# A change to a kernel

A Trainium2 kernel in raw Bass. Each change is traced through the code before it is run; then its result is given, and at the end why.

## The inputs

From the reference program:

~~~python
kernel_name = 'mk_hybrid_d1_jaxref_r8_f1d7cb'
~~~

The reference program's inputs, by name, type and shape:

~~~text
L0_attn_a_hidden_states: float32 [1, 2048, 256]
L0_attn_a_Wq: float32 [256, 384]
L0_attn_a_Wk: float32 [256, 384]
L0_attn_a_Wv: float32 [256, 384]
L0_attn_a_Wa: float32 [256, 6]
L0_attn_a_Wb: float32 [256, 6]
L0_attn_a_Wg: float32 [256, 384]
L0_attn_a_Wo: float32 [384, 256]
L0_attn_a_conv_q: float32 [384, 4]
L0_attn_a_conv_k: float32 [384, 4]
L0_attn_a_conv_v: float32 [384, 4]
L0_attn_a_rms_w: float32 [64]
L0_attn_b_Wq: float32 [256, 256]
L0_attn_b_Wkv: float32 [256, 64]
L0_attn_b_Wk: float32 [64, 256]
L0_attn_b_Wv: float32 [64, 256]
L0_attn_b_Wo: float32 [256, 256]
L0_ffn_gate_up_proj: float32 [8, 352, 256]
L0_ffn_down_proj: float32 [8, 256, 176]
L0_ffn_router_w: float32 [8, 256]
~~~

## The kernel

This version passes the check below. Parts that the changes do not touch are left out, as marked.

~~~python
from contextlib import ExitStack
import numpy as np
import concourse.bass as bass
from concourse import mybir
P = 128
F32 = mybir.dt.float32
F32R = mybir.dt.float32r
BF16 = mybir.dt.bfloat16
I32 = mybir.dt.int32
U32 = mybir.dt.uint32
ALU = mybir.AluOpType
ACT = mybir.ActivationFunctionType
AX = mybir.AxisListType
T, D = 2048, 256
KD = D // P
CH = 512
NCH = T // CH
TPC = CH // P
PAD = 4
EPS = 1e-5
HA, HV, TAPS = 6, 64, 4
UNITS = 2
VT, GT = 3, 3
NE, FH = 8, 176
# ... lines 25 to 36 left out
def before(it, k=1, n=1):
    return it * n + k
def build(nc, t, out):
    ctx = ExitStack()
    with ctx:
        def sb(name, shape, dt=F32):
            return ctx.enter_context(nc.sbuf_tensor(name, shape, dt))
# ... lines 44 to 52 left out
        xTf = sb("xTf", [P, KD, 2, CH])
# ... lines 54 to 60 left out
        bank = [ctx.enter_context(nc.psum_tensor(f"bank{i}", [P, 2, CH], F32)) for i in range(4)]
# ... lines 62 to 67 left out
        class Tail:
            def __init__(self, ph, base=0):
# ... lines 70 to 78 left out
                self.xT_ready = early_sem(f"xT{ph}")
# ... lines 80 to 117 left out
        def tail_act(act, tl, it):
            act.wait_ge(tl.xT_ready, now(it + tl.turn0))
            act.activation(xTh[:, :, bass.ds(it * CH + tl.base, CH)], psY[:], ACT.Copy).then_inc(tl.xh_ready, 1)
        def tail_rows_act(act, tl, it):
            act.wait_ge(tl.xT_ready, now(it + tl.turn0))
            act.activation(xTf[:, :, it % 2], psY[:], ACT.Copy).then_inc(tl.xh_ready, 1)
        t0 = Tail(0, base=PAD)
        m = Routed(nc, ctx, t, sem, xTf)
        tl = Tail("N")
        recurrence(nc, t, x, xn, xTh, xTl, xTf, yT, psY, bank, t0, tl, credit, tail_stats_dve, tail_xn_dve, tail_split_dve,
# ... lines 128 to 132 left out
        common = (x, xn, xTh, xTl, xTf, stats, meanvar, vareps, rstd, minus_half, bank, sem)
# ... lines 134 to 141 left out
def recurrence(nc, t, x, xn, xTh, xTl, xTf, yT, psY, bank, t0, tl, credit, tail_stats_dve, tail_xn_dve, tail_split_dve,
               tail_pool, tail_pe, tail_act, tail_rows_act, osem, ident, minus_half, m, consts_in, x_chunk):
    ctx = ExitStack()
    with ctx:
        def sb(name, shape, dt=F32):
            return ctx.enter_context(nc.sbuf_tensor(name, shape, dt))
# ... lines 148 to 198 left out
        scale_loads = [(wk_raw, t["wk"].rearrange("(k p) m -> p k m", p=P)),
                       (wq_raw, t["wq"].rearrange("(k p) m -> p k m", p=P)),
                       (freq, t["freq"].broadcast_to([P, F]))]
        angle_loads = [(ck_raw, t["ck"].rearrange("(o j) m -> o j m", o=1).broadcast_to([P, TAPS, F])),
                       (cq_raw, t["cq"].rearrange("(o j) m -> o j m", o=1).broadcast_to([P, TAPS, F]))]
# ... lines 204 to 244 left out
        LOGITS = slice(2 * NE * TPC, 3 * NE * TPC)
        NRMS = UNITS
        with nc.Block() as block:
            @block.sync
            def _(sp):
# ... lines 250 to 255 left out
                for dst, src in scale_loads:
                    sp.dma_start(dst, src).then_inc(scale_in, 16)
                for dst, src in angle_loads:
                    sp.dma_start(dst, src).then_inc(angle_in, 16)
                rows(1)
                for dst, src in value_loads:
                    sp.dma_start(dst, src).then_inc(value_in, 16)
                for dst, src in gate_loads:
                    sp.dma_start(dst, src).then_inc(gate_in, 16)
# ... lines 265 to 271 left out
            def _(pe):
# ... lines 273 to 288 left out
                def project(it, dst, wh, wl, c0, c1):
                    n = 0
                    for k in range(KD):
                        cols = bass.ds(it * CH + PAD, CH)
                        for wt, xx in ((wh, xTh), (wl, xTh), (wh, xTl)):
                            last = pe.matmul(dst, wt[:, k, c0:c1], xx[:, k, cols],
# ... lines 295 to 332 left out
                def rms_spread(it, u):
                    pe.wait_ge(rms_ready, now(it, u + 1, NRMS))
                    heads = (4, 5, 4, 5) if u else (0, 1, 2, 3)
                    for i in range(TPC):
                        for j, h in enumerate(heads):
                            last = pe.matmul(psF[32 * j:32 * (j + 1), u, i * P:(i + 1) * P],
                                             rms[:, i * HA + h:i * HA + h + 1].broadcast_to([P, 32]), ident[:],
# ... lines 340 to 381 left out
                def routed_logits(it):
# ... lines 383 to 385 left out
                    pe_logits(pe, m, xTf, it, psB[:, 0, LOGITS])
                for it in range(NCH):
# ... lines 388 to 407 left out
                    if ahead:
# ... lines 409 to 413 left out
                        if it > 0:
                            pe.wait_ge(m.route, routed(0, it - 1, COPIED))
# ... lines 416 to 425 left out
            def _(act):
# ... lines 427 to 434 left out
                def sigmoids(it):
# ... lines 436 to 440 left out
                    act.activation(sgh[:], sg[:], ACT.Copy).then_inc(sgh_ready, 1)
                def values_out(it):
                    act.wait_ge(halo_done, before(it))
                    for i in range(VT):
                        act.wait_ge(vg_ready, now(it, i + 1, NVG))
                        act.activation(vraw[:, i, PAD:PAD + CH], psV[:, i % 2], ACT.Copy).then_inc(vg_out, 1)
# ... lines 447 to 469 left out
                def angle_weights(u):
                    act.wait_ge(folded, 7 + u)
                    act.activation(wfh[:, :, :, u * P:(u + 1) * P], kq[:, :, :, u * P:(u + 1) * P], ACT.Copy).then_inc(wfh_done, 1)
                angle_weights(0)
                act.wait_ge(value_in, 16 * len(value_loads))
                act.activation(wvh[:], wv_raw, ACT.Copy).then_inc(wvh_done, 1)
                angle_weights(1)
                act.wait_ge(gate_in, 16 * len(gate_loads))
                act.activation(wgh[:], wg_raw, ACT.Copy).then_inc(wgh_done, 1)
# ... lines 479 to 486 left out
                for it in range(NCH):
# ... lines 488 to 501 left out
                    if it > 0:
                        act_counts(act, m, 0, it - 1, psB[:, 0])
# ... lines 504 to 509 left out
            def _(pool):
# ... lines 511 to 516 left out
                for dst, taps_of, src in ((kq, ck_raw, wk_raw), (qq, cq_raw, wq_raw)):
                    for k in range(KD):
                        pool.tensor_tensor(dst[:, k, :, P:2 * P], taps_of[:, :, P:2 * P],
                                           src[:, k, P:2 * P].unsqueeze(1).broadcast_to([P, TAPS, P]), ALU.mult).then_inc(unit1_folded, 1)
# ... lines 521 to 560 left out
            def _(dve):
# ... lines 562 to 583 left out
                def scaled():
                    dve.wait_ge(scale_in, 16 * len(scale_loads))
                    by_k = freq.unsqueeze(1).broadcast_to([P, KD, F])
                    dve.tensor_tensor(wk_raw, wk_raw, by_k, ALU.mult).then_inc(folded, 1)
                    dve.tensor_tensor(wq_raw, wq_raw, by_k, ALU.mult).then_inc(folded, 1)
                def fold(u):
                    cols = slice(u * P, (u + 1) * P)
                    if u == 0:
                        dve.wait_ge(folded, 2)
                        dve.wait_ge(angle_in, 16 * len(angle_loads))
                        for dst, taps_of, src in ((kq, ck_raw, wk_raw), (qq, cq_raw, wq_raw)):
                            for k in range(KD):
                                dve.tensor_tensor(dst[:, k, :, cols], taps_of[:, :, cols],
                                                  src[:, k, cols].unsqueeze(1).broadcast_to([P, TAPS, P]), ALU.mult).then_inc(folded, 1)
# ... lines 598 to 612 left out
                def gate_weights_low():
                    dve.wait_ge(wgh_done, 1)
                    dve.tensor_tensor(wgl[:], wg_raw, wgh[:].bitcast(F32), ALU.subtract).then_inc(wgl_done, 1)
                    dve.tensor_tensor(wof[:], wo_raw, rmsw[:].unsqueeze(2).broadcast_to([P, GT, D]), ALU.mult).then_inc(wgl_done, 1)
                def taps(it, j):
                    for i in range(VT):
                        src = vraw[:, i, PAD - TAPS + 1 + j:PAD - TAPS + 1 + j + CH]
                        if j == 0:
                            dve.wait_ge(vg_out, now(it, i + 1, NVG))
                            dve.tensor_scalar(vconv[:, i], src, convv[:, i, 0:1], None, ALU.mult)\
                               .then_inc(tap_done, 1)
                        else:
                            dve.wait_ge(tap_done, now(it, (j - 1) * VT + i + 1, NTAP))
                            dve.scalar_tensor_tensor(vconv[:, i], src, convv[:, i, j:j + 1], vconv[:, i],
# ... lines 627 to 629 left out
                def rotate(it):
                    dve.wait_ge(tap_done, now(it, NTAP, NTAP))
                    dve.wait_ge(sin_ready, now(it))
                    cos01 = whole[:, 0].unsqueeze(1).broadcast_to([P, 2, CH])
# ... lines 634 to 643 left out
                def write_scaled(it):
                    dve.wait_ge(rot_done, now(it, 8, NROT))
                    dve.wait_ge(beta_ready, now(it))
                    beta01 = psB[:, 0].unsqueeze(1).broadcast_to([P, 2, CH])
# ... lines 648 to 661 left out
                def outputs(it, u):
# ... lines 663 to 668 left out
                    dve.tensor_tensor(sq[:, 0:2], gate[:, 0:2], psF[:, 0].unsqueeze(1).broadcast_to([P, 2, CH]), ALU.mult)\
# ... lines 670 to 698 left out
                for it in range(NCH):
# ... lines 700 to 717 left out
                    if it > 0:
                        group = Routing(dve, m, 0, it - 1)
                        group.take(psB[:, 0, LOGITS])
                        group.compare()
                        group.choose()
# ... lines 723 to 726 left out
                    if it > 0:
                        group.counts_taken()
                        group.slots()
                        group.difference()
                        group.payload(xn)
# ... lines 732 to 738 left out
                table.tiles()
                table.experts()
                tail_xn_dve(dve, tl, NCH - 1)
                table.rows()
class Routed:
    def __init__(self, nc, octx, t, sem, xTf):
        def sb(name, shape, dt=F32):
            return octx.enter_context(nc.sbuf_tensor("f_" + name, shape, dt))
        self.gu = sb("wgu", [P, KD, NE * 2 * FH])
        self.wd_in_dram, self.wgu_in_dram = t["wd"], t["wgu"]
        self.down = ExitStack()
        self.lower = sb("lower", [P, NE * NE])
        self.tri, self.ones = sb("tri", [P, P], BF16), sb("ones", [P, P], BF16)
        self.tile_index = sb("tile", [P, PART[1]])
        self.first_row = sb("first", [P, NE])
# ... lines 754 to 760 stand in the diff
        self.both = sb("both", [P, NE, TPC], BF16)
        self.prod = sb("prod", [P, 2, NE, TPC])
        self.lv = sb("lv", [P, 2, TPC])
        self.diff = sb("diff", [P, TPC])
        self.ones8 = sb("ones8", [P, NE * TPC])
        self.counts = sb("counts", [P, COUNTS])
        self.next = sb("next", [P, NE])
        self.half = sb("half", [P, 1])
        self.slot = sb("slot", [P, NE, TPC])
        self.slotf = sb("slotf", [P, 2, TPC])
        self.slots = sb("slots", [P, NGRP, 2, TPC], U32)
        self.cnt, self.tiles_e, self.ends, self.done, self.weight = (
            sb(n, [P, NE]) for n in ("cnt", "tiles", "ends", "done", "weight"))
        self.past, self.pastw = (c[:].rearrange("p t n -> p (t n)")[:, 0:PART[1] * NE].rearrange("p (n e) -> p n e", e=NE)
                                 for c in (self.cmp1, self.cmp2))
# ... lines 776 to 782 left out
        self.lg_ready, self.pre_ready = sem("f_lg"), sem("f_pre")
        self.route, self.tanh_done, self.th_done = sem("f_route"), sem("f_tanh"), sem("f_th_done")
# ... lines 785 to 787 left out
    def load(self, sp, t, wfl_done):
        sp.dma_start(self.r_raw[:], t["wr"].rearrange("(k p) m -> p k m", p=P)).then_inc(self.small_in, 16)
        sp.dma_start(self.t_raw[:], t["tri"]).then_inc(self.small_in, 16)
        sp.dma_start(self.lower[:], t["lower"].broadcast_to([P, NE * NE])).then_inc(self.small_in, 16)
        sp.dma_start(self.tile_index[:], t["tile"].broadcast_to([P, PART[1]])).then_inc(self.small_in, 16)
        sp.dma_start(self.first_row[:], t["first"].broadcast_to([P, NE])).then_inc(self.small_in, 16)
# ... lines 794 to 797 left out
        for q in range(FILLS):
            part = self.xs[q * NE * T // FILLS:(q + 1) * NE * T // FILLS].rearrange("(t p) d -> p t d", p=P)
            sp.dma_start(part, self.zero.unsqueeze(1).broadcast_to([P, NE * T // FILLS // P, XW])).then_inc(self.filled, 16)
# ... lines 801 to 825 left out
NGRP = T // P // TPC
# ... lines 827 to 830 left out
TAKEN, RANKED, COPIED, SLOTS_KNOWN, DIFF_KNOWN, PAYLOAD = 1, 9, 10, 15, 18, 20
# ... lines 832 to 834 left out
TURN_STEPS = NGRP * PAYLOAD + sum(TABLE_STEPS)
def steps_of(kind, i):
    return PAYLOAD if kind == "g" else TABLE_STEPS[i]
def known(turn, kind, i, n):
    earlier = ORDER[:ORDER.index((kind, i))]
    return turn * TURN_STEPS + sum(steps_of(*part) for part in earlier) + n
def routed(turn, g, n):
    return known(turn, "g", g, n)
def table_known(turn, part):
    return known(turn, "t", part, TABLE_STEPS[part])
def group_no(turn, g):
    return turn * NGRP + g
def tile_no(turn, j):
    return turn * NG + j
def uses(n, i, ring):
    return (n - 1 - i) // ring + 1 if n > i else 0
def pe_logits(pe, m, xT, g, dst):
    for i in range(TPC):
# ... lines 853 to 858 stand in the diff
    pe.matmul(dst[:, 0:NE * TPC], m.tri[:], chosen, start=True, stop=False, skip_group_check=True)
    ranks = dst[:, 0:NE * TPC].rearrange("p (e i) -> p e i", e=NE)
    for n in range(1, TPC):
        pe.matmul(ranks[:, :, n:TPC], m.ones[:], m.both[:, :, 0:TPC - n], start=False, stop=n == TPC - 1, skip_group_check=True)
    for i in range(TPC):
        mm = pe.matmul(dst[:, NE * TPC:COUNTS], m.ones[:], m.both[:, :, i], start=i == 0, stop=i == TPC - 1, skip_group_check=True)
    mm.then_inc(m.pre_ready, 1)
def act_counts(act, m, turn, g, src):
    act.wait_ge(m.pre_ready, group_no(turn, g) + 1)
    act.activation(m.counts[:], src[:, 0:COUNTS], ACT.Copy).then_inc(m.route, 1)
# ... lines 869 to 874 stand in the diff
        self.dve.wait_ge(self.m.route, routed(self.turn, self.g, self.n))
# ... lines 876 to 887 stand in the diff
        self.step(dve.tensor_tensor(m.cmp2[:].rearrange("p t (e j) -> p t e j", e=NE), by_j, by_e, ALU.is_gt))
        self.step(dve.tensor_tensor(m.cmp1[:], m.cmp1[:], m.cmp2[:], ALU.max))
    def choose(self):
        dve, m = self.dve, self.m
        by_expert = m.rank[:].rearrange("p t e -> p e t")
        self.step(dve.tensor_reduce(m.rank[:], m.cmp1[:].rearrange("p t (e j) -> p t e j", e=NE), AX.X, ALU.add))
        self.step(dve.tensor_scalar(m.both[:], by_expert, 1.5, None, ALU.is_lt))
        self.step(dve.tensor_scalar(m.pick[:, 0], by_expert, 0.0, None, ALU.is_equal))
        self.step(dve.tensor_scalar(m.pick[:, 1], by_expert, 1.0, None, ALU.is_equal))
        assert self.n == RANKED
    def take_counts(self, src):
        dve, m = self.dve, self.m
        dve.wait_ge(m.pre_ready, group_no(self.turn, self.g) + 1)
        self.step(dve.tensor_copy(m.counts[:], src[:, 0:COUNTS]))
        assert self.n == COPIED
    def counts_taken(self):
        self.n += 1
        self.dve.wait_ge(self.m.route, routed(self.turn, self.g, self.n))
        assert self.n == COPIED
    def slots(self):
        dve, m = self.dve, self.m
        ranks = m.counts[:, 0:NE * TPC].rearrange("p (e i) -> p e i", e=NE)
        self.step(dve.tensor_tensor(m.slot[:], ranks, m.next[:].unsqueeze(2).broadcast_to([P, NE, TPC]), ALU.add))
        self.step(dve.tensor_tensor(m.prod[:], m.pick[:], m.slot[:].unsqueeze(1).broadcast_to([P, 2, NE, TPC]), ALU.mult))
        self.step(dve.tensor_reduce(m.slotf[:], m.prod[:].rearrange("p c e i -> p c i e"), AX.X, ALU.add))
        self.step(dve.tensor_copy(m.slots[:, self.g], m.slotf[:]))
        self.step(dve.tensor_tensor(m.next[:], m.next[:], m.counts[:, NE * TPC:COUNTS], ALU.add))
# ... lines 915 to 921 stand in the diff
        assert self.n == DIFF_KNOWN
    def payload(self, xn):
        dve, m, mine = self.dve, self.m, slice(self.g * TPC, (self.g + 1) * TPC)
        if self.turn and self.g == 0:
            dve.tensor_scalar(xn[:, :, X_TOKEN], m.token[:], 2.0 * T, None, ALU.add)
        self.step(dve.tensor_tensor(m.prod[:, 0], m.pick[:, 0], m.first_row[:].unsqueeze(2).broadcast_to([P, NE, TPC]), ALU.mult))
        self.step(dve.tensor_reduce(xn[:, mine, X_EXPERT], m.prod[:, 0].rearrange("p e i -> p i e"), AX.X, ALU.add))
        assert self.n == PAYLOAD
class Table:
    def __init__(self, dve, m, turn, part):
        self.dve, self.m, self.turn, self.part, self.n = dve, m, turn, part, 0
    def step(self, ins):
        self.n += 1
        ins.then_inc(self.m.route, 1)
        self.dve.wait_ge(self.m.route, known(self.turn, "t", self.part, self.n))
# ... lines 937 to 948 left out
    def experts(self):
# ... lines 950 to 952 left out
        self.step(dve.tensor_tensor(m.past[:, 0:n], m.tile_index[:, 0:n].unsqueeze(2).broadcast_to([P, n, NE]),
                                    m.ends[:].unsqueeze(1).broadcast_to([P, n, NE]), ALU.is_ge))
        self.step(dve.tensor_reduce(m.index[:, 0:n], m.past[:, 0:n], AX.X, ALU.add))
        self.step(dve.tensor_tensor(m.pastw[:, 0:n], m.past[:, 0:n], w[:].unsqueeze(1).broadcast_to([P, n, NE]), ALU.mult))
        self.step(dve.tensor_reduce(m.begun[:, 0:n], m.pastw[:, 0:n], AX.X, ALU.add))
    def rows(self):
# ... lines 959 to 970 left out
        assert self.n == TABLE_STEPS[self.part]
X_SHARE, X_TANH, X_TOKEN, X_EXPERT = range(D, D + 4)
NOWHERE = 2.0 ** 20
def act_tanh(act, m, xn, turn, g):
    act.wait_ge(m.route, routed(turn, g, DIFF_KNOWN))
    act.activation(xn[:, g * TPC:(g + 1) * TPC, X_TANH], m.diff[:], ACT.Tanh, scale=0.5).then_inc(m.tanh_done, 1)
    act.wait_ge(m.tanh_done, group_no(turn, g) + 1)
    act.activation(xn[:, g * TPC:(g + 1) * TPC, X_SHARE], xn[:, g * TPC:(g + 1) * TPC, X_TANH], ACT.Identity, bias=m.half[:, 0:1], scale=-0.5)\
       .then_inc(m.th_done, 1)
def pool_scatter(pool, m, xn, turn, g, i, c):
    if i == 0 and c == 0:
        pool.wait_ge(m.filled, 16 * FILLS)
        pool.wait_ge(m.route, routed(turn, g, PAYLOAD))
        pool.wait_ge(m.th_done, group_no(turn, g) + 1)
# ... lines 985 to 987 left out
def experts(nc, m, x, xn, xTh, xTl, xTf, stats, meanvar, vareps, rstd, minus_half, bank, osem, sems, ident, last, lead=None,
# ... lines 989 to 994 left out
    turn = int(last)
    g3 = NGRP - 1
# ... lines 997 to 1001 left out
    with ctx:
        def sb(name, shape, dt=F32):
            return ctx.enter_context(nc.sbuf_tensor(f"f{turn + 1}_{name}", shape, dt))
# ... lines 1005 to 1013 left out
        BR = NGRP if last else 2
# ... lines 1015 to 1026 left out
        back_in = [[sem(f"back_in{g}{e}") for e in range(2)] for g in range(NGRP)]
        mix_done, x_new = sem("mix"), sem("x_new")
        st_done, mv_done, ve_done, rstd_done, off_done, mean_done = sem("st"), sem("mv"), sem("ve"), sem("rstd"), sem("off"), sem("mean")
        xn_done, xT_done, xh_done, xl_done = sem("xn"), sem("xT"), sem("xh"), sem("xl")
# ... lines 1031 to 1035 left out
        with nc.Block() as block:
            @block.sync
            def _(sp):
                def load(j):
                    g = tiles(j)
                    if j == 0:
                        sp.wait_ge(m.route, table_known(turn, 0))
                        sp.wait_ge(m.sent, 16 * 2 * TPC * group_no(turn, g3))
                    if j == G0:
                        sp.wait_ge(m.route, table_known(turn, 1))
                        sp.wait_ge(m.sent, 16 * 2 * TPC * group_no(turn, NGRP))
# ... lines 1047 to 1051 left out
                def bring(g):
# ... lines 1053 to 1055 left out
                    for e, taken in enumerate((x_new, mix_done)):
                        if g >= BR:
                            sp.wait_ge(taken, group_no(turn, g - BR) + 1)
# ... lines 1059 to 1066 left out
                for g in range(NGRP):
# ... lines 1068 to 1070 left out
                if last:
                    for g in range(NGRP):
                        sp.wait_ge(mix_done, group_no(turn, g) + 1)
                        sp.dma_start(out[g * TPC * P:(g + 1) * TPC * P].rearrange("(b p) d -> p b d", p=P),
                                     xgrp(g).rearrange("p (b d) -> p b d", d=D)).then_inc(stored, 16)
                    sp.wait_ge(stored, 16 * NGRP)
            @block.gpsimd
            def _(pool):
# ... lines 1079 to 1104 left out
                for g in range(NGRP):
# ... lines 1106 to 1108 left out
                if not last:
                    deviation(NGRP - 1)
            @block.tensor
            def _(pe):
# ... lines 1113 to 1120 left out
                def gate_up(j):
                    g = tiles(j)
                    if j == G0:
                        pe.wait_ge(m.route, table_known(turn, 1))
# ... lines 1125 to 1163 left out
                pe_logits(pe, m, xTf, g3, psZ)
# ... lines 1165 to 1188 left out
            def _(act):
                def x_out(j):
# ... lines 1191 to 1194 left out
                    act.activation(xt[:, g % 2], psX[:, 0:D], ACT.Copy).then_inc(xt_done, 1)
# ... lines 1196 to 1201 left out
                def y_copy(j):
# ... lines 1203 to 1207 left out
                    act.activation(yout[:, g % YB], psY[:, g % 2, 0:D], ACT.Copy, scale=share[:, g % AR:g % AR + 1])\
# ... lines 1209 to 1214 left out
                def unit_high(g):
                    act.wait_ge(xT_done, g + 1)
                    act.activation(xTh[:, :, g * CH:(g + 1) * CH], psU[:], ACT.Copy).then_inc(xh_done, 1)
# ... lines 1218 to 1242 left out
            def _(dve):
                def aim(j):
# ... lines 1245 to 1247 left out
                    if j == G0:
                        dve.wait_ge(m.route, table_known(turn, 1))
# ... lines 1250 to 1271 left out
                def second_rows(g):
                    dve.wait_ge(back_in[g][1], 16 * (turn + 1))
                    dve.wait_ge(x_new, group_no(turn, g) + 1)
                    dve.tensor_tensor(xgrp(g), xgrp(g), back[:, g % BR, 1].rearrange("p b d -> p (b d)"), ALU.add).then_inc(mix_done, 1)
                def unit_stats(g):
                    dve.wait_ge(mix_done, group_no(turn, g) + 1)
# ... lines 1278 to 1286 left out
                def unit_low(g):
                    dve.wait_ge(xh_done, g + 1)
                    dve.tensor_tensor(xTl[:, :, g * CH:(g + 1) * CH], psU[:], xTh[:, :, g * CH:(g + 1) * CH].bitcast(F32),
                                      ALU.subtract).then_inc(xl_done, 1)
                group, table = Routing(dve, m, turn, g3), Table(dve, m, turn, 1)
                group.take(psZ)
                group.compare()
                group.choose()
                for s in range(STEPS):
# ... lines 1296 to 1301 left out
                    if s == RANKS_AT:
                        group.take_counts(psZ[:, P:2 * P])
                        group.slots()
                    if s == RANKS_AT + 1:
                        group.difference()
                        group.payload(xn)
# ... lines 1308 to 1316 left out
                for g in range(NGRP):
# ... lines 1318 to 1328 left out
                if not last:
                    unit_low(NGRP - 1)
# ... lines 1331 to 1377 left out
def attention(nc, t, routing, x, xn, xTh, xTl, xTf, stats, meanvar, vareps, rstd, minus_half, bank, sem, ident):
    NB = T // P
    NHC = NB // 2
# ... lines 1381 to 1389 left out
    if True:
        def sb(name, shape, dt=F32):
            return ctx.enter_context(nc.sbuf_tensor("b_" + name, shape, dt))
# ... lines 1393 to 1400 left out
        maskf = xTf[:, 0, 0, 0:2 * P].rearrange("p (a c) -> p a c", a=2)
# ... lines 1402 to 1422 left out
        psO, psJ = bank[2][:, 0], bank[2][:, 1]
# ... lines 1424 to 1441 left out
        mt_ready, nmt_done, nm_in = sem("b_mt"), sem("b_nmt"), [sem("b_nm_in0"), sem("b_nm_in1")]
# ... lines 1443 to 1450 left out
        xn_done, xT_ready, xh_done = sem("b_xn"), sem("b_xT"), sem("b_xh")
        def quad(n, u):
            return NQUAD * n + u
        def halves(n):
            return 96 * (n // 2 + 1)
        def ring(n):
            return slice((n % RING) * P, (n % RING + 1) * P)
        def ring2(hc):
            return slice((2 * hc % RING) * P, (2 * hc % RING + 2) * P)
        def xblk(b):
            return x[:, b * D:(b + 1) * D]
        NSTEP = NQUAD + 1
        PERIODS = NB + 4
        PROJ = {}
        for hc in range(1, NHC):
            PROJ[2 * hc - 2, 0] = ("lat", hc)
            PROJ[2 * hc - 2, 2] = ("q", hc)
# ... lines 1468 to 1476 stand in the diff
        SEND = {at: (g, *SENDS[k]) for g, places in SEND.items() for k, at in enumerate(places)}
        def stack_q(sp, hc):
            sp.wait_ge(ql_done, hc + 1)
            if hc < RING // 2:
                sp.wait_ge(q_pads, 2 * (hc + 1))
            if hc >= 3:
                sp.wait_ge(t_ready, quad(2 * hc - 5, NQUAD))
            for half in range(2):
                for blk, src in enumerate((qh, ql, qh)):
                    rows = slice(64 * half + HD * blk, 64 * half + HD * blk + HD)
                    sp.dma_start(QS[rows, :, ring2(hc)].bitcast(F32),
                                 src[64 * half:64 * half + 64].bitcast(F32)).then_inc(q_in[hc % 2], 16)
        def stack_k(sp, hc):
            sp.wait_ge(kl_done, hc + 1)
            if hc < RING // 2:
# ... lines 1492 to 1494 left out
            for half in range(2):
                for blk, src in enumerate((kh, kh, kl)):
                    rows = slice(64 * half + HD * blk, 64 * half + HD * blk + HD)
                    sp.dma_start(KS[rows, :, ring2(hc)].bitcast(F32),
                                 src[64 * half:64 * half + 64].bitcast(F32)).then_inc(k_in[hc % 2], 16)
        def project(pe, dst, name, c0, c1, hc):
            n = 0
            for k in range(KD):
                for w, xx in ((wh, xTh), (wl, xTh), (wh, xTl)):
                    mm = pe.matmul(dst, w[name][:, k, c0:c1], xx[:, k, hc * 2 * P:(hc + 1) * 2 * P],
                                   start=n == 0, stop=n == 3 * KD - 1)
                    n += 1
            return mm
        def project_task(pe, what, hc):
            if what == "lat":
                if hc == 0:
                    pe.wait_ge(wl_done, 1)
                else:
                    pe.wait_ge(v_done, hc)
                if 2 * hc - 2 >= 5:
                    pe.wait_ge(xh_done, 2 * hc - 6)
                project(pe, psJ[0:LAT, 0:2 * P], "bkv", 0, LAT, hc).then_inc(lat_ready, 1)
            elif what == "q":
                if hc == 0:
                    pe.wait_ge(wl_done, 2)
# ... lines 1520 to 1527 stand in the diff
            elif what == "k":
                if hc == 0:
                    pe.wait_ge(wl_done, 3)
                pe.wait_ge(ql_done, hc + 1)
                if 2 * hc - 2 >= 4:
                    pe.wait_ge(xh_done, 2 * hc - 5)
                for g in range(KD):
                    for n, (w, z) in enumerate(((wh, lath), (wl, lath), (wh, latl))):
                        mm = pe.matmul(psJ[:, g * 2 * P:(g + 1) * 2 * P], w["bk"][:, g * P:(g + 1) * P], z[:],
                                       start=n == 0, stop=n == 2)
                mm.then_inc(k_ready, 1)
            else:
                if hc == 0:
                    pe.wait_ge(wl_done, 4)
                pe.wait_ge(kl_done, hc + 1)
                if hc >= 1:
                    pe.wait_ge(nmt_done, 2 * hc - 1)
                for j in range(2):
                    for n, (w, z) in enumerate(((wh, lath), (wl, lath), (wh, latl))):
                        mm = pe.matmul(psJ[:, j * D:(j + 1) * D], z[:, j * P:(j + 1) * P], w["bv"][:],
                                       start=n == 0, stop=n == 2)
                mm.then_inc(v_ready, 1)
        def high_task(act, what, hc):
            if what == "lat":
# ... lines 1552 to 1554 left out
                act.activation(lath[:], psJ[0:LAT, 0:2 * P], ACT.Copy).then_inc(lath_done, 1)
            elif what == "q":
# ... lines 1557 to 1559 left out
                act.activation(qh[:].rearrange("p k c -> p (k c)"), psJ, ACT.Copy).then_inc(qh_done, 1)
            elif what == "k":
# ... lines 1562 to 1564 left out
                act.activation(kh[:].rearrange("p k c -> p (k c)"), psJ, ACT.Copy).then_inc(kh_done, 1)
            else:
# ... lines 1567 to 1572 left out
                act.activation(V[:, r:r + 2, :, 0:HD],
                               psJ.rearrange("p (j h d) -> p j h d", j=2, d=HD), ACT.Copy).then_inc(v_done, 1)
        def low_task(dve, what, hc):
            if what == "lat":
                dve.wait_ge(lath_done, hc + 1)
                dve.tensor_tensor(latl[:], psJ[0:LAT, 0:2 * P], lath[:].bitcast(F32), ALU.subtract).then_inc(latl_done, 1)
            elif what == "q":
                dve.wait_ge(qh_done, hc + 1)
                dve.tensor_tensor(ql[:].rearrange("p k c -> p (k c)"), psJ,
                                  qh[:].rearrange("p k c -> p (k c)").bitcast(F32), ALU.subtract).then_inc(ql_done, 1)
            elif what == "k":
                dve.wait_ge(kh_done, hc + 1)
                dve.tensor_tensor(kl[:].rearrange("p k c -> p (k c)"), psJ,
# ... lines 1586 to 1602 left out
        pads = [(dst, r, hc, value, signal) for hc in range(RING // 2) for dst, value, signal in pads for r in (32, 96)]
        def pad(pool, i):
            dst, r, hc, value, signal = pads[i]
            pool.memset(dst[r:r + 32, :, ring2(hc)].bitcast(F32), value).then_inc(signal, 1)
# ... lines 1607 to 1609 left out
        def weights_high(act):
            for i, n in enumerate(shapes):
                act.wait_ge(w_in[n], 16)
                act.activation(wh[n][:], raw[n], ACT.Copy).then_inc(wh_done, 1)
# ... lines 1614 to 1618 left out
        def masks(dve):
# ... lines 1620 to 1626 left out
            dve.tensor_copy(eye8[:], ident[:, 0:PERSIST].unsqueeze(1).broadcast_to([P, HB // 2, PERSIST])).then_inc(masks_done, 1)
        lead = dict(load_weights=load_weights, stack_first=stack_first, pad=pad, pads=len(pads), padded=padded, weights_high=weights_high,
                    weights_low=weights_low, masks=masks, project=project_task, high=high_task, low=low_task)
    def periods():
# ... lines 1631 to 1638 left out
        with nc.Block() as block:
            @block.sync
            def _(sp):
                def max_rows(n):
                    sp.wait_ge(nmt_done, n + 1)
# ... lines 1644 to 1647 left out
                for n in range(PERIODS):
                    if 0 <= n - 1 < NB:
                        max_rows(n - 1)
                    hc = n // 2 + 1
                    if hc < NHC and n % 2 == 0:
                        stack_q(sp, hc)
                        stack_k(sp, hc)
                    if n == NB - 1:
                        sp.wait_ge(v_done, NHC)
                        for hc in (NHC - 2, NHC - 1):
# ... lines 1658 to 1662 left out
            def _(pool):
# ... lines 1664 to 1689 left out
                for n in range(PERIODS):
                    b = n - LEAD
                    for u in range(NSTEP):
                        if 0 <= b < NB and u >= 1:
# ... lines 1694 to 1696 left out
                        if u == 1 and 0 <= n - 4 < NB:
                            rstd_of(n - 4)
            @block.tensor
            def _(pe):
# ... lines 1701 to 1731 left out
                def scores_persist(n):
                    pe.wait_ge(m_done, quad(n, NQUAD))
                    if n == 1:
                        pe.wait_ge(kp_done, 2 * (NQUAD + 1))
                        pe.matmul(psS[:, 0, 0:2 * P], maskT[:, 1],
                                  eye[:, 0:PERSIST].unsqueeze(1).broadcast_to([P, HB, PERSIST]), start=True, stop=True)
# ... lines 1738 to 1804 left out
                def max_transposed(n):
                    pe.wait_ge(nm_done, n + 1)
                    if n % 2 == 1 and n // 2 + 2 <= NHC - 1:
                        pe.wait_ge(latl_done, n // 2 + 3)
                    elif n % 2 == 0 and n // 2 + 1 <= NHC - 1:
                        pe.wait_ge(kl_done, n // 2 + 2)
                    elif n >= 4:
                        pe.wait_ge(xh_done, n - 3)
                    pe.transpose(psJ[0:HB, 0:P], nm[:, n % 2], ident[:]).then_inc(mt_ready, 1)
# ... lines 1814 to 1820 left out
                def project_out(b):
                    pe.wait_ge(ol_done, b + 1)
                    if b == 0:
                        pe.wait_ge(wl_done, 5)
                    n = 0
                    for k in range(KD):
                        for oo, w in ((oTh, wh), (oTl, wh), (oTh, wl)):
                            mm = pe.matmul(psY[:, D:2 * D], oo[:, k], w["bo"][:, k], start=n == 0, stop=n == 3 * KD - 1)
                            n += 1
                    mm.then_inc(y_ready, 1)
                def tail_transposed(b):
                    pe.wait_ge(xn_done, b + 1)
                    if b > 0:
                        pe.wait_ge(xh_done, b)
                    hc = (b + 4) // 2 + 1 if b % 2 == 0 else (b + 5) // 2
                    if hc < NHC:
# ... lines 1837 to 1847 stand in the diff
                pe.wait_ge(masks_done, 3)
                for n in range(PERIODS):
                    b = n - LEAD
                    for u in range(NSTEP):
                        if u == 0 and 1 <= b < NB:
                            transposed_persist(b)
                        if n < NB and u < NQUAD:
                            scores(n, u)
                        if 0 <= b < NB and u > 0:
                            transposed(b, u - 1)
                        if u == 1 and 0 <= b < NB:
                            values_persist(b)
                        if u == 2 and 0 <= b < NB:
                            values(b, 0)
                        if u == 0 and 0 <= b - 1 < NB:
                            values(b - 1, NQUAD - 1)
                            if b >= 2:
                                project_out(b - 2)
                        if u == 0 and b - 1 == NB:
                            project_out(b - 2)
                        if u == 1 and 0 <= n - 3 < NB:
                            values_back(n - 3)
                        if u == 4 and 0 <= n - 4 < NB:
                            tail_transposed(n - 4)
                        if u == 4 and 1 <= n < NB:
                            scores_persist(n)
                        if u == 3 and 0 <= n - 3 < NB:
                            out_transposed(n - 3)
                        if u >= 3 and 0 <= b < NB:
                            values(b, u - 2)
                        if (n, u) in PROJ:
# ... lines 1879 to 1895 stand in the diff
                def expo(b, u):
                    act.wait_ge(t_ready, quad(b, u) + 1)
                    if quad(b, u) >= 2:
                        act.wait_ge(pv_done, quad(b, u) - 1)
                    dst = prob[:, quad(b, u) % 2]
                    if b == 0:
                        ins = act.activation(dst.rearrange("p h (i w k) -> p h i w k", i=2, w=2)[:, :, :, 1],
                                             own_t[:, :, :, 1], ACT.Exp, scale=SCALE)
                    else:
                        ins = act.activation(dst, psT[:], ACT.Exp, scale=SCALE)
                    ins.then_inc(e_done, 1)
                def expo_persist(b):
                    act.wait_ge(tp_ready, b)
                    act.wait_ge(vp_done, b)
                    act.activation(pp[:], psT[:, 0, 0:2 * P], ACT.Exp, scale=SCALE).then_inc(ep_done, 1)
                def values_out(b):
                    act.wait_ge(pv_done, quad(b, NQUAD))
                    if b > 0:
                        act.wait_ge(o_ready, b)
                    act.activation(OT[:], psO, ACT.Copy).then_inc(ot_done, 1)
                def max_out(n):
                    act.wait_ge(mt_ready, n + 1)
                    if n >= 2:
                        act.wait_ge(nm_in[n % 2], 32 * (n // 2))
                    act.activation(nmT[:, n % 2], psJ[0:HB, 0:P], ACT.Copy).then_inc(nmt_done, 1)
                def out_high(b):
                    act.wait_ge(oT_ready, b + 1)
                    if b > 0:
                        act.wait_ge(y_ready, b)
# ... lines 1925 to 1930 stand in the diff
                    b = n - LEAD
                    for u in range(NSTEP):
                        if 0 <= b < NB:
                            if u > 0:
                                expo(b, u - 1)
                            elif b >= 1:
                                expo_persist(b)
                        if u == 0 and 0 <= b - 1 < NB:
                            values_out(b - 1)
                        if u == 4 and 0 <= n - 4 < NB:
                            tail_high(n - 4)
                        if (n, u) in PROJ:
                            high_task(act, *PROJ[n, u])
                        if u == 1 and 0 <= n - 1 < NB:
# ... lines 1945 to 1950 stand in the diff
            def _(dve):
                def maxima(n, u):
                    dve.wait_ge(s_ready, quad(n, u) + 1)
                    if n > 0:
                        dve.copy_predicated(own_s[:, :, :, 1],
                                            later[:].unsqueeze(1).unsqueeze(1).broadcast_to([P, 2, 2, P]),
                                            own_s[:, :, :, 0]).then_inc(sel_done, 1)
                        dve.wait_ge(sel_done, quad(n - 1, u) + 1)
                    dve.tensor_reduce(mo[:, :, 2 * u:2 * u + 2], own_s[:, :, :, 1], AX.X, ALU.max).then_inc(m_done, 1)
                def maxima_persist(n):
                    if n >= 2:
                        dve.wait_ge(mt_ready, n - 1)
                    if n == 0:
                        dve.wait_ge(m_done, quad(0, NQUAD))
                        dve.tensor_scalar(nm[:, 0], mo[:].rearrange("p h s -> p (h s)"), -1.0, None, ALU.mult).then_inc(nm_done, 1)
# ... lines 1966 to 1973 left out
                def normalize(b):
# ... lines 1975 to 1979 left out
                    dve.tensor_tensor(on[:].rearrange("p (h d) -> p h d", d=HD), o_heads[:, :, 0:HD],
                                      rinv[:].unsqueeze(2).broadcast_to([P, HB, HD]), ALU.mult).then_inc(on_done, 1)
# ... lines 1982 to 2001 left out
                for n in range(PERIODS):
                    b = n - LEAD
                    for u in range(NSTEP):
                        if n < NB and u < NQUAD:
                            maxima(n, u)
                        if (n, u) in PROJ and u == 0:
                            low_task(dve, *PROJ[n, u])
                        if u == 1 and 0 <= n - 4 < NB:
                            add_and_stats(n - 4)
                        if u == 2:
                            if 0 <= n - 3 < NB:
                                normalize(n - 3)
                            if 0 <= n - 4 < NB:
                                tail_norm(n - 4)
                        if u == 3 and (n, 2) in PROJ:
                            low_task(dve, *PROJ[n, 2])
                        if u == 4:
                            if 0 <= n - 3 < NB:
                                out_low(n - 3)
                            if n < NB:
# ... lines 2022 to 2037 stand in the diff
                            table = Table(dve, m, 1, 0)
                            table.tiles()
                            table.experts()
                            table.rows()
        ctx.close()
    return lead, periods
def attention_inputs(a):
    g = lambda n: np.asarray(a["L0_attn_b_" + n])
    r, c = np.arange(P)[:, None], np.arange(P)[None, :]
    mask = np.stack([np.where(r > c, 0.0, MASKED), np.where(r <= c, 0.0, MASKED)], 1)
    order = np.arange(D).reshape(D // 64, 4, HD).transpose(0, 2, 1).reshape(-1)
    heads = [g_ * 8 + half * 4 + j for j in range(4) for g_ in range(2) for half in range(2)]
    byslot = np.concatenate([np.arange(h * HD, (h + 1) * HD) for h in heads])
    return {"bq": g("Wq")[:, order], "bkv": g("Wkv"), "bk": g("Wk")[:, order], "bv": g("Wv")[:, byslot],
            "bo": g("Wo")[byslot],
            "bmask": mask.astype(np.float32), "blater": (c > r).astype(np.int32)}
# ... lines 2054 to 2064 left out
~~~

## The check

Each version is built for the chip and then run in the instruction-level simulator with its race detector on. The run must end, and the outputs must be finite and agree with the reference within bounds. A version can fail by a data race, a semaphore race, a deadlock, NaN or inf, wrong values, a read of memory that it has not written, or a refusal by the build. The simulator fills memory that was never written with NaN and refuses most reads of bytes that still belong to an earlier tile.

## Change 1, to the kernel above

~~~diff
--- before.py
+++ after.py
@@ -754,7 +754,7 @@
         self.token = sb("token", [P, NGRP * TPC])
         self.zero = xTf[:, 0, 1, 0:XW]
         self.r_raw, self.t_raw = sb("wr_raw", [P, KD, NE]), sb("tri_raw", [P, P])
-        self.L = sb("L", [P, TPC, NE])
+        self.L = sb("L", [P, 2, TPC, NE])
         self.cmp1, self.cmp2 = sb("cmp1", [P, TPC, NE * NE]), sb("cmp2", [P, TPC, NE * NE])
         self.rank = sb("rank", [P, TPC, NE])
         self.pick = sb("pick", [P, 2, NE, TPC])
@@ -853,6 +853,21 @@
         for k in range(KD):
             mm = pe.matmul(dst[:, i * NE:(i + 1) * NE], xT[:, k, g % 2, i * P:(i + 1) * P], m.r_raw[:, k], start=k == 0, stop=k == KD - 1)
     mm.then_inc(m.lg_ready, 1)
+def pe_block_logits(pe, m, xT, b, dst):
+    for k in range(KD):
+        mm = pe.matmul(dst[:, 0:NE], xT[:, k, b // TPC % 2, b % TPC * P:(b % TPC + 1) * P], m.r_raw[:, k], start=k == 0, stop=k == KD - 1)
+    if b % TPC == TPC - 1:
+        mm.then_inc(m.lg_ready, 1)
+def act_block_logits(act, m, b, src):
+    g, i = b // TPC, b % TPC
+    if i == 0:
+        act.wait_ge(m.route, routed(1, max(g - 1, 0), 0))
+    if i < TPC - 1:
+        act.activation(m.L[:, g % 2, i], src[:, 0:NE], ACT.Copy)
+    else:
+        act.wait_ge(m.route, routed(1, g, 0))
+        act.wait_ge(m.lg_ready, group_no(1, g) + 1)
+        act.activation(m.L[:, g % 2, i], src[:, 0:NE], ACT.Copy).then_inc(m.route, 1)
 def pe_ranks(pe, m, turn, g, dst):
     pe.wait_ge(m.route, routed(turn, g, RANKED))
     chosen = m.both[:].rearrange("p e i -> p (e i)")
@@ -869,6 +884,11 @@
 class Routing:
     def __init__(self, dve, m, turn, g):
         self.dve, self.m, self.turn, self.g, self.n = dve, m, turn, g, 0
+        self.L = m.L[:, g % 2]
+    def logits_taken(self):
+        self.n += 1
+        self.dve.wait_ge(self.m.route, routed(self.turn, self.g, self.n))
+        assert self.n == TAKEN
     def step(self, ins):
         self.n += 1
         ins.then_inc(self.m.route, 1)
@@ -876,12 +896,12 @@
     def take(self, src):
         dve, m = self.dve, self.m
         dve.wait_ge(m.lg_ready, group_no(self.turn, self.g) + 1)
-        self.step(dve.tensor_copy(m.L[:], src[:, 0:TPC * NE].rearrange("p (t e) -> p t e", e=NE)))
+        self.step(dve.tensor_copy(self.L, src[:, 0:TPC * NE].rearrange("p (t e) -> p t e", e=NE)))
         assert self.n == TAKEN
     def compare(self):
         dve, m = self.dve, self.m
-        by_e = m.L[:].unsqueeze(3).broadcast_to([P, TPC, NE, NE])
-        by_j = m.L[:].unsqueeze(2).broadcast_to([P, TPC, NE, NE])
+        by_e = self.L.unsqueeze(3).broadcast_to([P, TPC, NE, NE])
+        by_j = self.L.unsqueeze(2).broadcast_to([P, TPC, NE, NE])
         low = m.lower[:].unsqueeze(1).broadcast_to([P, TPC, NE * NE])
         self.step(dve.tensor_tensor(m.cmp1[:].rearrange("p t (e j) -> p t e j", e=NE), by_j, by_e, ALU.is_ge))
         self.step(dve.tensor_tensor(m.cmp1[:], m.cmp1[:], low, ALU.mult))
@@ -915,7 +935,7 @@
         assert self.n == SLOTS_KNOWN
     def difference(self):
         dve, m = self.dve, self.m
-        self.step(dve.tensor_tensor(m.prod[:], m.pick[:], m.L[:].rearrange("p i e -> p e i").unsqueeze(1)
+        self.step(dve.tensor_tensor(m.prod[:], m.pick[:], self.L.rearrange("p i e -> p e i").unsqueeze(1)
                                     .broadcast_to([P, 2, NE, TPC]), ALU.mult))
         self.step(dve.tensor_reduce(m.lv[:], m.prod[:].rearrange("p c e i -> p c i e"), AX.X, ALU.add))
         self.step(dve.tensor_tensor(m.diff[:], m.lv[:, 1], m.lv[:, 0], ALU.subtract))
@@ -1468,9 +1488,14 @@
             PROJ[2 * hc - 2, 4] = ("k", hc)
             PROJ[2 * hc - 1, 2] = ("v", hc)
         m = routing
-        LOGITS = {(9, 3): 0, (13, 3): 1, (16, 1): 2}
-        RANKS = {(10, 1): 0, (14, 1): 1, (16, 3): 2}
-        RATIOS = {(10, 4): 0, (14, 4): 1, (17, 0): 2}
+        COMPARE = {(9, 0): 0, (13, 0): 1, (16, 2): 2}
+        CHOOSE = {(9, 1): 0, (13, 1): 1, (16, 2): 2}
+        RANKS = {(9, 3): 0, (13, 3): 1, (16, 3): 2}
+        PLACE = {(9, 4): 0, (13, 4): 1, (16, 4): 2}
+        WEIGH = {(10, 0): 0, (14, 0): 1, (16, 4): 2}
+        RATIOS = {(10, 2): 0, (14, 2): 1, (17, 0): 2}
+        LATE_LOGITS = (16, 1)
+        ROUTED_BLOCKS = (NGRP - 1) * TPC
         SEND = {0: [(n, u) for n in (11, 12, 13, 14) for u in (0, 3)],
                 1: [(n, u) for n in (15, 16) for u in (0, 2, 3, 4)],
                 2: [(n, u) for n in (17, 18) for u in range(1, NSTEP)]}
@@ -1520,8 +1545,8 @@
                 pe.wait_ge(latl_done, hc + 1)
                 if hc >= 2:
                     pe.wait_ge(nmt_done, 2 * hc - 2)
-                if (2 * hc - 2, 1) in RANKS:
-                    pe.wait_ge(m.route, routed(1, RANKS[2 * hc - 2, 1], COPIED))
+                if (2 * hc - 3, 3) in RANKS:
+                    pe.wait_ge(m.route, routed(1, RANKS[2 * hc - 3, 3], COPIED))
                 for g in range(KD):
                     mm = project(pe, psJ[:, g * 2 * P:(g + 1) * 2 * P], "bq", g * P, (g + 1) * P, hc)
                 mm.then_inc(q_ready, 1)
@@ -1837,11 +1862,8 @@
                         pe.wait_ge(ql_done if b % 2 == 0 else v_done, hc + 1)
                     else:
                         pe.wait_ge(nmt_done, min(b + 4, NB))
-                    for u in range(4):
-                        if (b + 4, u) in LOGITS:
-                            pe.wait_ge(m.route, routed(1, LOGITS[b + 4, u], TAKEN))
-                        if (b + 4, u) in RANKS:
-                            pe.wait_ge(m.route, routed(1, RANKS[b + 4, u], COPIED))
+                    if 0 <= b - 1 < ROUTED_BLOCKS - 1:
+                        pe_block_logits(pe, m, xTf, b - 1, psJ[:, 2 * P:3 * P])
                     for k in range(KD):
                         mm = pe.transpose(psJ[:, k * P:(k + 1) * P], xn[:, b, k * P:(k + 1) * P], ident[:])
                     mm.then_inc(xT_ready, 1)
@@ -1879,17 +1901,13 @@
                             project_task(pe, *PROJ[n, u])
                         if u == 1 and 0 <= n - 1 < NB:
                             max_transposed(n - 1)
-                        if (n, u) in LOGITS:
-                            g = LOGITS[n, u]
-                            pe.wait_ge(xh_done, TPC * (g + 1))
-                            if n // 2 + 1 < NHC and n % 2 == 1:
+                        if (n, u) == LATE_LOGITS:
+                            pe.wait_ge(xh_done, ROUTED_BLOCKS)
+                            pe_block_logits(pe, m, xTf, ROUTED_BLOCKS - 1, psJ[:, 2 * P:3 * P])
+                        if (n, u) in RANKS:
+                            if n // 2 + 1 < NHC:
                                 pe.wait_ge(v_done, n // 2 + 2)
-                            else:
-                                pe.wait_ge(nmt_done, min(n, NB))
-                            pe_logits(pe, m, xTf, g, psJ[:, 2 * P:4 * P])
-                        if (n, u) in RANKS:
                             pe.wait_ge(nmt_done, min(n, NB))
-                            pe.wait_ge(xh_done, n - 4)
                             pe_ranks(pe, m, 1, RANKS[n, u], psJ[:, 3 * P:4 * P])
             @block.scalar
             def _(act):
@@ -1925,6 +1943,8 @@
                     act.activation(oTh[:].rearrange("p k c -> p (k c)"), psY[:, 0:D], ACT.Copy).then_inc(oh_done, 1)
                 def tail_high(b):
                     act.wait_ge(xT_ready, b + 1)
+                    if 0 <= b - 1 < ROUTED_BLOCKS - 1:
+                        act_block_logits(act, m, b - 1, psJ[:, 2 * P:3 * P])
                     act.activation(xTf[:, :, b // TPC % 2, b % TPC * P:(b % TPC + 1) * P],
                                    psJ[:, 0:D].rearrange("p (k c) -> p k c", k=KD), ACT.Copy).then_inc(xh_done, 1)
                 for n in range(PERIODS):
@@ -1945,6 +1965,8 @@
                             max_out(n - 1)
                         if u == 3 and 0 <= n - 3 < NB:
                             out_high(n - 3)
+                        if (n, u - 1) == LATE_LOGITS:
+                            act_block_logits(act, m, ROUTED_BLOCKS - 1, psJ[:, 2 * P:3 * P])
                         if (n, u) in RATIOS:
                             act_tanh(act, m, xn, 1, RATIOS[n, u])
             @block.vector
@@ -2022,16 +2044,17 @@
                                 maxima_persist(n)
                             if (n, u) in PROJ:
                                 low_task(dve, *PROJ[n, u])
-                        if (n, u) in LOGITS:
-                            group = Routing(dve, m, 1, LOGITS[n, u])
-                            group.take(psJ[:, 2 * P:4 * P])
-                        if (n, u - 1) in LOGITS:
+                        if (n, u) in COMPARE:
+                            group = Routing(dve, m, 1, COMPARE[n, u])
+                            group.logits_taken()
                             group.compare()
+                        if (n, u) in CHOOSE:
                             group.choose()
                         if (n, u) in RANKS:
                             group.take_counts(psJ[:, 3 * P:4 * P])
-                        if (n, u - 1) in RANKS:
+                        if (n, u) in PLACE:
                             group.slots()
+                        if (n, u) in WEIGH:
                             group.difference()
                             group.payload(xn)
                         if (n, u) == (17, 2):
~~~

### Trace

**Step 1. Inventory, in diff order.**
- `m.L` grows to `[P, 2, TPC, NE]`, 128 bytes more per partition.
- `pe_block_logits` is new. It makes one block's logits with two matmuls into 8 columns and increments `lg_ready` on each fourth block.
- `act_block_logits` is new. ACT copies PSUM to `m.L[:, g % 2, i]` and increments `route` on the fourth block.
- `Routing` gets `self.L` and `logits_taken`. `take`, `compare` and `difference` use `self.L`.
- The schedules change: COMPARE, CHOOSE, RANKS at (9,3), (13,3), (16,3), PLACE, WEIGH, RATIOS, LATE_LOGITS (16,1), ROUTED_BLOCKS.
- The "q" projection's COPIED wait is re-keyed to `(2 * hc - 3, 3)`.
- `tail_transposed` loses its TAKEN and COPIED waits and gains block logits into `psJ[:, 2 * P:3 * P]`.
- The PE loop replaces LOGITS by the late block. RANKS loses `xh_done` and gains a `v_done` wait.
- ACT gains block reads in `tail_high` and a late one at (16,2).
- DVE is re-placed over the new steps.

**Step 2. Shapes and constants.** TPC = 512/128 = 4, T/P = 16 and NGRP = 4, so ROUTED_BLOCKS = 12. `tail_transposed(b)` runs at (b+4, 4). With `0 <= b - 1 < 11` it handles blocks 0..10 for b = 1..11, and block 11 is the late one. All twelve are covered once. Each output is [128, 8] fp32 in `psJ`, which is `bank[2][:, 1]`: 512 fp32, exactly one 2 KiB bank. Growth of 128 bytes is small. The ACT copy PSUM to SBUF is legal.

**Step 3. Are the xTf columns written before the block matmul reads them?** Block b-1 is read after `pe.wait_ge(xh_done, b)`, and `tail_high(b-1)` makes that increment after writing xTf. The late block waits `xh_done` 12. Half `b // TPC % 2` agrees with the writer. When `tail_high(8)` rewrites half 0, block 3's matmuls ran long before, and `xT_ready` follows them in PE order. This closes.

**Step 4. The route counter.** Block 3 is copied at (8,4): ACT waits `routed(1, 0, 0)` and `lg_ready` 5, then increments to TAKEN. Compare follows at (9,0). Block 7 at (12,4) waits `routed(1, 1, 0)`; group 0's payload ended at (10,0). Block 11 at ACT (16,2) waits `routed(1, 2, 0)`; group 1's payload ended at (14,0). DVE is waiting for TAKEN at those moments, so the two incrementers alternate. `L[g % 2]` reuse by group 2 waits `routed(1, 1, 0)`, after group 0's last read in `difference`. No cycle shows: at (16,2) DVE needs ACT, ACT needs PE (16,1), and PE needs `xh_done` 12 from (15,4).

**Step 5. Does the next PE writer of psJ wait for ACT's block read?** ACT reads the logits before the copy that increments `xh_done`. On even n, "k" waits `xh_done` 2hc-5, which is b+1 for b = 2hc-6. After odd n, "lat" waits `xh_done` 2hc-6, again b+1. At (16,1), `max_transposed(15)` waits `xh_done` 12. These hold.

**Step 6. First ranks, group 0 at (9,3).** PE runs `pe_ranks` into `psJ[:, 3 * P:4 * P]`, whose last matmul increments `pre_ready`. DVE then runs `take_counts`, reading that region and bringing `route` to COPIED. What is PE's next psJ write? At (9,4), `tail_transposed(5)`. Its waits are `xn_done` 6, `xh_done` 5 and, with hc = 5, `v_done` 6.
- `v_done` 6 is ACT's V copy from (9,2).
- `xh_done` 5 comes from (8,4).
- `xn_done` 6 belongs to block 5's normalization. The line that increments it is left out; `tail_norm(5)` sits at (9,2) on DVE, ahead of `take_counts`.

None of them stands for COPIED. The removed loop, `if (b + 4, u) in RANKS: pe.wait_ge(... COPIED)`, did exactly that. The re-keyed wait in "q" acts for hc = 6 at (10,2), which is after the tail at (9,4), "lat" at (10,0) and `max_transposed(9)` at (10,1).

**Step 7. Can another printed line order it?** `scores_persist(9)` waits `m_done` quad(9, NQUAD), but it stands after `tail_transposed` in the loop, and that maximum precedes `take_counts` on DVE. `transposed(b, 3)` precedes the tail; its waits are left out. So block 4's matmuls into columns 256..263 and the transposes into columns 0..255 can run while DVE reads columns 384 onward. The bytes differ, the bank and quadrants are the same. The Trainium skill's PSUM page says that TensorE writing and VectorE reading one bank and quadrant together collide, even at disjoint columns, and that guarding must be by bank.

**Step 8. The other two ranks.** At (13,3), `tail_transposed(9)` at (13,4) waits only `v_done` 8 beside the `xn` and `xh` waits. There is no hc = 8, so no "q" wait follows at all. At (16,3), `tail_transposed(12)` waits `nmt_done` 16, again not COPIED. The same hole appears three times. ACT's `tail_high(5)` can meet DVE's counts read in the same bank as well.

**Step 9. The late logits at (16,1).** PE runs `max_transposed(15)` into `psJ[0:HB, 0:P]`, incrementing `mt_ready`. ACT's `max_out(15)` then reads that. PE's next psJ work is the late block, guarded only by `pe.wait_ge(xh_done, ROUTED_BLOCKS)`. `max_transposed(15)` has already waited for `xh_done` 12, so this wait holds nothing back. The old code had `pe.wait_ge(nmt_done, min(n, NB))` before its logits here. Nothing now keeps the matmul off the bank while ACT reads. Here both PE instructions are adjacent in the printed loop, with no left-out line between them.

**Step 10. Values.** Do the `start=True` matmuls disturb an open group? PE closes the ranks groups before (9,4), and start clears bits, not data, so the counts stay put. `LATE_LOGITS` data survive until ACT (16,2), because RANKED depends on TAKEN. Apart from the collisions the results would agree.

**Step 11. Weighing.** Routing order, L buffering and block coverage hold. Two bank guards are gone: COPIED before the tail, and `nmt_done` before the late logits. The first is met at (9,3)/(9,4), the second at (16,1). The forecast is a PSUM bank race on `psJ`. The doubt is whether left-out waits order the tail, or whether the detector looks only at overlapping bytes.

Verdict before the run: it fails with a data race (chance of passing: 14 in 100).

### Result

The version failed with a data race.

~~~text
PsumBankConflict: PSUM bank conflict (core 0): DVE READ(bank2) and the earlier PE WRITE(bank2) both use PSUM bank 5, partitions 0-31, and nothing orders them: the earlier instruction is PE instruction #2196 and engine DVE is only synchronized with PE instructions through #2184.
Prior Instruction I-7525 :  PE Matmult out=[dt.float32@bank2_set+640:[[1024, 128], [1, 128]]] in=[dt.float32@ident_sb_set:[[128, 128], [1, 128]], dt.float32@xn_set+1488:[[4352, 128], [1, 128]]] start_tensor_calc=True stop_tensor_calc=True is_transpose=True tile_size=(128, 128) tile_position=(0, 0)  update:S[b_xT]++1
Current Instruction I-9679 : DVE TensorCopy wait:S[f_pre]>=5 out=[dt.float32@f_counts_set:[[40, 128], [1, 40]]] in=[dt.float32@bank2_set+896:[[1024, 128], [1, 40]]]  update:S[f_route]++1
~~~

## Trying a fix

Step 6 found this. The prior line's `xn_set+1488` (5*272+128) and `bank2_set+640` are `tail_transposed(5)`, k=1; the current line's `f_pre` 5 and `+896` are group 0's `take_counts`. Step 8's sites need the same COPIED wait; step 9's needs `nmt_done` 16.

~~~diff
--- before.py
+++ after.py
@@ -1863,4 +1863,6 @@
                     else:
                         pe.wait_ge(nmt_done, min(b + 4, NB))
+                    if (b + 4, 3) in RANKS:
+                        pe.wait_ge(m.route, routed(1, RANKS[b + 4, 3], COPIED))
                     if 0 <= b - 1 < ROUTED_BLOCKS - 1:
                         pe_block_logits(pe, m, xTf, b - 1, psJ[:, 2 * P:3 * P])
@@ -1904,4 +1906,5 @@
                         if (n, u) == LATE_LOGITS:
                             pe.wait_ge(xh_done, ROUTED_BLOCKS)
+                            pe.wait_ge(nmt_done, min(n, NB))
                             pe_block_logits(pe, m, xTf, ROUTED_BLOCKS - 1, psJ[:, 2 * P:3 * P])
                         if (n, u) in RANKS:
~~~

The tails at (9,4), (13,4) and (16,4) now start after the counts are copied, and the late logits after `max_out(15)`. Neither wait closes a cycle: PE issues the ranks and `max_transposed(15)` before it waits, and DVE and ACT reach their reads without the held work. What remains is the risk of a fault in left-out lines, or of a counter or buffer conflict that the first message hid. Chance of passing: 86 in 100.

The patched version passed the check.

The pass confirms that the added waits close the reported fault and that no further one shows in the simulator; the patched version was not run on a chip. It cures the fault. It gives up the overlap of DVE's counts copy with the tail that follows. The re-keyed wait in "q" is now redundant, since the tail at (9, 4) waits for the same count earlier. The late-logits wait rests on the code: no run tested it alone.

## Why change 1 failed

The deciding rule is the one on the Trainium skill's PSUM page: guard by bank and quadrant, since TensorE writing while VectorE reads one bank collides even at disjoint columns, with error 1004 and wrong reads. Before the change, the COPIED waits in `tail_transposed` and "q", and `nmt_done` before the logits, protected these lines. A chip would raise that error if the two overlap in time (not run).

The trace in hindsight. Steps 6 and 7 decided it, and both hold. Step 4 says that DVE is waiting for TAKEN when ACT copies a group's last block, which the printed lines do not show: DVE may still be at other work. What keeps the two incrementers apart is that DVE's next increment of `route` stands behind its wait in `logits_taken`. Steps 6 and 7 left open whether unseen lines, the increment of `xn_done` and the waits of `transposed`, order the two; #2184 against #2196 settles that they do not. It also settles that disjoint columns of one bank count. Step 8's other two places and step 9's late logits against `max_out(15)` are not in the failing version's message. The patched version orders them all: the COPIED wait covers all three ranks, and `pe.wait_ge(nmt_done, min(n, NB))` stands before the late block.

To carry over. When a reader of a shared PSUM bank moves to another step, find the next instruction on each other engine that touches that bank in the reader's quadrants, at any column, and check that a wait, or a chain of waits, orders that instruction after the reader, and not only a later one.
